# A change to a kernel

A Trainium2 kernel in raw Bass. Each change is traced through the code before it is run; then its result is given, and at the end why.

## The inputs

From the reference program:

~~~python
kernel_name = 'mk_seq_preln_d2_jaxref_r8_3b0ab9'
~~~

The reference program's inputs, by name, type and shape:

~~~text
L0_attn_x: float32 [8, 256, 256]
L0_attn_w_qkv: float32 [256, 768]
L0_attn_w_out: float32 [256, 256]
L0_attn_q_gamma: float32 [16]
L0_attn_k_gamma: float32 [16]
L0_ffn_router_w: float32 [16, 256]
L0_ffn_router_bias: float32 [16]
L0_ffn_Wu: float32 [16, 256, 128]
L0_ffn_Wg: float32 [16, 256, 128]
L0_ffn_Wd: float32 [16, 128, 256]
L0_ffn_Su: float32 [1, 256, 256]
L0_ffn_Sg: float32 [1, 256, 256]
L0_ffn_Sd: float32 [1, 256, 256]
L1_attn_w_q: float32 [256, 256]
L1_attn_w_kv: float32 [32, 256]
L1_attn_w_proj: float32 [256, 256]
L1_attn_b_proj: float32 [256]
L1_ffn_router_w: float32 [256, 32]
L1_ffn_router_bias: float32 [32]
L1_ffn_w_gate: float32 [32, 256, 128]
L1_ffn_w_up: float32 [32, 256, 128]
L1_ffn_w_down: float32 [32, 128, 256]
L1_ffn_sw_gate: float32 [256, 256]
L1_ffn_sw_up: float32 [256, 256]
L1_ffn_sw_down: float32 [256, 256]
~~~

## The kernel

This version passes the check below. Parts that the changes do not touch are left out, as marked.

~~~python
from contextlib import ExitStack, contextmanager
import math
import concourse.bass as bass
from concourse import mybir
F32 = mybir.dt.float32
F32R = mybir.dt.float32r
I32 = mybir.dt.int32
ALU = mybir.AluOpType
ACT = mybir.ActivationFunctionType
AX_X = mybir.AxisListType.X
P = 128
H = 256
FC = H // P
B, N = 8, 256
T = B * N
NT = T // P
TB = N // P
NH, HD = 16, 16
PAIRS = NH // 2
STK = 4 * HD
QUADS = PAIRS // 2
TRI = N + P
HV = 32
HALF_HEADS = NH // 2
# ... lines 25 to 32 left out
WCOLS = 2 * FC * P + H
BIG = 3.0e38
GROUPS, TOP_GROUPS, ROUTED_SCALE = 8, 4, 2.5
NPB = 4
EXPERTS = (16, 32)
TOPK = (2, 8)
PAD = 16
REGION = P + T
NOWHERE = 1 << 20
# ... lines 42 to 48 stand in the diff
    return T * TOPK[layer] // P + EXPERTS[layer] - 1
def ds(start, size):
    return bass.DynSlice(start, size)
def numbers(nc, engine, tab, first, end, b, top):
    if b % QUAD:
        return []
# ... lines 55 to 84 left out
def stage(nc, name):
    with semaphores(nc) as make, ExitStack() as ctx:
        psum = ctx.enter_context(nc.psum_tensor(name + "psum", [P, 8, 512], F32))
        yield make, psum, ctx.enter_context(nc.Block())
def passed(eng, sem):
    eng.sem_inc(sem, 1)
def split_passes(hi_a, lo_a, hi_b, lo_b):
    return ((hi_a, hi_b), (hi_a, lo_b), (lo_a, hi_b))
def prepare(nc, env, x_tiles, weights, rope, tri_dram):
# ... lines 94 to 97 left out
    with semaphores(nc) as make_sem, ExitStack() as ctx:
        mask = ctx.enter_context(nc.sbuf_tensor("setup_mask", [P, P], F32))
        head = ctx.enter_context(nc.sbuf_tensor("setup_head", [P, 2, NH], F32))
# ... lines 101 to 105 left out
        raws = [ctx.enter_context(nc.sbuf_tensor(f"raw{i}", w[1], F32)) for i, w in enumerate(weights)]
        loaded = [make_sem(f"weights_loaded{i}") for i in range(len(weights))]
        first_loaded = make_sem("first_loaded")
        rope_loaded = make_sem("rope_loaded")
        gamma_loaded = make_sem("gamma_loaded")
        tri_loaded = make_sem("tri_loaded")
        zeroed = make_sem("zeroed")
        hi_done = make_sem("weights_hi_done")
        lo_done = make_sem("weights_lo_done")
        made = make_sem("made")
        rounded = make_sem("rounded")
        tables_done = make_sem("tables_done")
        block = ctx.enter_context(nc.Block())
        @block.sync
        def _(sp):
            sp.dma_start(env["x"][:, 0:TB], x_tiles[:, 0:TB]).then_inc(first_loaded, 16)
            sp.dma_start(cs[:, 0], rope_c.rearrange("(t p) d -> p t d", p=P)).then_inc(rope_loaded, 16)
            sp.dma_start(cs[:, 1], rope_s.rearrange("(t p) d -> p t d", p=P)).then_inc(rope_loaded, 16)
            sp.dma_start(tri[:], tri_dram).then_inc(tri_loaded, 16)
            sp.dma_start(env["x"][:, TB:NT], x_tiles[:, TB:NT]).then_inc(env["x_loaded"], 16)
            sp.wait_ge(first_loaded, 16)
        @block.gpsimd
        def _(pool):
# ... lines 129 to 139 left out
            nc.gpsimd.affine_select(out=head[:], in_=head[:], compare_op=ALU.is_ge, fill=0.0, base=0,
                                    pattern=[[-STK, 2], [-2, NH]], channel_multiplier=1).then_inc(made, 1)
            pool.wait_ge(made, 2)
            nc.gpsimd.affine_select(out=head[:], in_=head[:], compare_op=ALU.is_ge, fill=0.0, base=1,
                                    pattern=[[STK, 2], [2, NH]], channel_multiplier=-1).then_inc(made, 1)
# ... lines 145 to 148 left out
        def _(act):
            for (dram, *_), raw, sem in zip(weights, raws, loaded):
                act.dma_start(raw[:], dram).then_inc(sem, 16)
            for (_, _, hi, _), raw, sem in zip(weights, raws, loaded):
# ... lines 153 to 155 left out
        def _(dve):
# ... lines 157 to 163 left out
            nc.vector.tensor_tensor(sel_head[:], head[:, 0].unsqueeze(2).to_broadcast([P, NH, P]),
                                    head[:, 1].unsqueeze(2).to_broadcast([P, NH, P]), ALU.add).then_inc(rounded, 1)
            for i, ((_, _, hi, lo), raw, sem) in enumerate(zip(weights, raws, loaded)):
# ... lines 167 to 184 left out
def attention(nc, env, layer, wts, shared_stage, front=None, ahead_of_moe=None):
# ... lines 186 to 190 left out
    multi = layer == 0
    NK = NH if multi else 1
    QK = (NH + NK) * HD
    VW = NK * HD
    groups = [(0, 4, False), (4, 4, False)] + ([(8, 4, True), (12, 4, True)] if multi else [(8, 1, True)])
    NG = len(groups)
    NF = TB * NG
    NQ, NV = 3, 4
    group_order = [0, 2, 4, 6, 1, 3, 5, 7] if multi else [0, 2, 3, 5, 1, 4]
    group_slots = ([], [], [0], [1], [2, 3], [4, 5], [6], [7]) if multi else ([], [], [0], [1], [2, 3], [4], [5], [])
    copy_slots = ([7], [], [], [0], [1], [2, 3], [4, 5], [6]) if multi else ([], [], [], [0], [1], [2, 3], [4], [5])
    rounds = range(-3, B + 3 if front is None else B + 4)
    def live(s):
        return 0 <= s < B
# ... lines 205 to 210 left out
    if ahead_of_moe is not None:
        moe_stats_at = {(B, 0): [0], (B, 1): [1], (B, 2): [2], (B, 4): [3], (B, 5): [4], (B, 6): [5], (B + 1, 0): [6],
                        (B + 2, 0): [7]}
        moe_rstd_at = {(B, 3): (0, 3), (B, 7): (3, 6), (B + 1, 0): (6, 7), (B + 2, 0): (7, 8)}
        moe_apply_at = {(B, 7): [0, 1], (B + 1, 0): [2], (B + 1, 1): [3], (B + 1, 2): [4], (B + 1, 3): [5],
                        (B + 1, 4): [6], (B + 2, 1): [7]}
        moe_pe = {(B + 1, 0): ["x0"], (B + 1, 1): ["x1", "l0"], (B + 1, 2): ["x2", "l1"], (B + 1, 4): ["l2", "x3"],
                  (B + 1, 6): ["x4", "l3"], (B + 1, 7): ["x5", "l4", "x6", "l5"], (B + 2, 0): ["l6"],
                  (B + 2, 2): ["x7"], (B + 2, 3): ["l7"]}
# ... lines 220 to 222 left out
    turns = [(name, i + lag) for i in rounds for name, lag in (
        [("maxT", -1)] + front_turn("chT", -4) + [("yT", 2)] + moe_turns(i, 0, 2) + front_turn("ranks", -4) + [("half1", -2)] + group_turns(0, 3)
# ... lines 225 to 227 left out
    place = {turn: n for n, turn in enumerate(turns)}
# ... lines 229 to 231 left out
    if front is not None:
        unit_pe = {(B + 1, 0): [("up", 0)], (B + 1, 2): [("up", 1)], (B + 1, 3): [("down", 0)], (B + 1, 5): [("down", 1)],
                   (B + 1, 7): [("up", 2)], (B + 2, 1): [("up", 3)], (B + 2, 2): [("down", 2)], (B + 2, 6): [("down", 3)]}
        unit_act = {(B + 1, 1): 0, (B + 1, 3): 1, (B + 2, 0): 2, (B + 2, 2): 3}
        unit_dve = {(B + 1, 1): [("keep", 0)], (B + 1, 3): [("keep", 1)], (B + 1, 4): [("add", 0)], (B + 1, 6): [("add", 1)],
                    (B + 2, 0): [("keep", 2)], (B + 2, 2): [("keep", 3)], (B + 2, 3): [("add", 2)], (B + 2, 7): [("add", 3)]}
        front["units_begun"] = 4
    exp_scale = HD ** -0.5 if multi else 1.0
    pre = f"a{layer}_"
    make_sem, psum, block = shared_stage
    with ExitStack() as ctx:
        def sb(name, shape, dt=F32):
            return ctx.enter_context(nc.sbuf_tensor(pre + name, shape, dt))
        def sem(name):
            return make_sem(pre + name)
# ... lines 247 to 254 left out
        else:
            m_rows, m_xT, m_logits = ahead_of_moe["rows"], ahead_of_moe["xT"], ahead_of_moe["logits"]
            held_rows, held_xT = m_rows[:].rearrange("p t n -> p (t n)"), m_xT[:].rearrange("p c n -> p (c n)")
            homes = {"qk_raw": (held_rows, 0), "rot_c": (held_rows, TB * QK), "rot_s": (held_rows, 2 * TB * QK),
                     "masked": (held_rows, 3 * TB * QK), "rotated": (held_xT, 0),
                     "sq": (held_xT, TB * QK), "y": (held_xT, 2 * TB * QK), "v0": (held_xT, 2 * TB * QK + TB * H)}
        def wide(name, shape):
            if name not in homes:
                return sb(name, shape)
# ... lines 264 to 290 stand in the diff
        o = sb("o", [P, TB, NH, HD])
        oT_hi = sb("oT_hi", [P, FC, N], F32R)
        oT_lo = sb("oT_lo", [P, FC, N], F32R)
        if ahead_of_moe is not None:
            m_stats = sb("m_stats", [P, NT, 6])
            m_mv = sb("m_mv", [P, NT, 2])
            m_var_eps = sb("m_var_eps", [P, NT])
            m_rstd = sb("m_rstd", [P, NT])
        if front is not None:
# ... lines 300 to 322 left out
            eligible = sb("eligible", [P, TB, E])
            replaced = sb("replaced", [P, TB, E])
            total = sb("total", [P, TB])
            chosen_r = sb("chosen_r", [P, TB, E], F32R)
            chosen_both = sb("chosen_both", [P, E])
            chT = sb("chT", [E, TB, P], F32R)
# ... lines 329 to 334 stand in the diff
        t_out = [sem(f"t_out{i}") for i in range(2)]
        y_ready = sem("y_ready")
        yT_ps = sem("yT_ps")
        yT_hi_done = sem("yT_hi_done")
        qk_ps = sem("qk_ps")
        v_ps = sem("v_ps")
# ... lines 341 to 352 left out
        max_done = sem("max_done")
        max_stacked = sem("max_stacked")
        maxT_ps = sem("maxT_ps")
        st_ps = sem("st_ps")
# ... lines 357 to 405 left out
        def table(tab, t, lo=0, hi=HD):
            return tab[:, t, :, lo:hi].unsqueeze(2).to_broadcast([P, 2, NH, hi - lo])
        def all_heads(ap, t):
            return ap[:, t, :].rearrange("p (h d) -> p h d", d=HD)
        def copy_group(copy, s, i):
# ... lines 411 to 413 left out
            cols = slice(t * P, (t + 1) * P)
            if is_key:
                at = first - PAIRS
                last = copy(kT[s % NQ][:, at:at + count, cols], src)
            else:
                last = copy(qT[s % NQ][:, first:first + count, cols], src)
            last.then_inc(t_out[bank(gs[i], s)], 1)
        def q_stack(t):
            return stack[:, t, 0:NH * STK].rearrange("p (h r d) -> p h r d", r=4, d=HD)
        def k_stack(t):
            if multi:
                return stack[:, t, NH * STK:].rearrange("p (h r s d) -> p h r s d", r=2, s=2, d=HD)
            return stack[:, t, NH * STK:].rearrange("p (c r s d) -> p c r s d", c=2, r=2, s=2, d=HD)
        def q_part(ap, t):
            return ap[:, t, 0:NH * HD].rearrange("p (h d) -> p h d", d=HD).unsqueeze(2).to_broadcast([P, NH, 2, HD])
        def k_part(ap, t):
            c = ap[:, t, NH * HD:QK]
            if multi:
                return c.rearrange("p (h d) -> p h d", d=HD).unsqueeze(2).to_broadcast([P, NH, 2, HD])
            return c.unsqueeze(1).unsqueeze(1).to_broadcast([P, 2, 2, HD])
        @block.tensor
        def _(pe):
            def proj_transpose(s):
                pe.wait_ge(y_ready, s + 1)
                turn_free(pe, "yT", s)
                for c in range(FC):
                    for t in range(TB):
                        last = nc.tensor.transpose(t_bank("yT", s)[:, c * N + t * P:c * N + (t + 1) * P],
                                                   y[:, t, c * P:(c + 1) * P], ident[:])
                last.then_inc(yT_ps, 1)
            def project(out, t, lo, hi, first):
                n = 0
                for c in range(FC):
                    for a, w in split_passes(yT_hi, yT_lo, wqkv_hi, wqkv_lo):
                        last = nc.tensor.matmul(out, a[:, c, t * P:(t + 1) * P], w[:, c, lo:hi],
                                                start=first and n == 0, stop=n == 3 * FC - 1,
# ... lines 450 to 452 left out
            def proj_qk(s, t):
                if t == 0:
                    turn_done(pe, "yT", s)
                    wait(pe, v_done if multi else raw_done, s if multi else TB * s)
# ... lines 457 to 459 left out
                cols = QK if multi else QK + VW
                project(ps_p[:, 0:cols], t, 0, cols, True).then_inc(qk_ps, 1)
            def proj_v(s):
                if not multi:
# ... lines 464 to 466 left out
                for t in range(TB):
                    last = project(ps_p[:, t * VW:(t + 1) * VW], t, QK, QK + VW, t == 0)
                last.then_inc(v_ps, 1)
            def proj_group(s, n):
                i = group_order[n]
                t, g = divmod(i, NG)
                first, count, _ = groups[g]
# ... lines 474 to 476 left out
                for k in range(count):
                    last = nc.tensor.transpose(t_bank(gs[i], s)[:, k * P:(k + 1) * P].bitcast(F32R),
                                               stack[:, t, (first + k) * P:(first + k + 1) * P], ident_r[:])
                last.then_inc(group_ps, 1)
            def half_rows(hh):
                return slice(hh * STK, (hh + 1) * STK)
            def keys(s, j, hh):
                return kT[s % NQ][half_rows(hh), j if multi else 0]
            def queries(s, j, hh):
                return qT[s % NQ][half_rows(hh), j]
            def scores(s, j):
                if j in (0, PAIRS // 2):
                    for i in group_order[0:4 if j == 0 else NF]:
                        turn_done(pe, gs[i], s)
                wait(pe, max_done, PAIRS * s + j)
                banks = [ring[:, hh] for hh in range(2)]
                for hh, out in enumerate(banks):
                    nc.tensor.matmul(out[:, 0:P], queries(s, j, hh)[:, 0:P], keys(s, j, hh)[:, 0:P],
                                     start=True, stop=False, skip_group_check=True)
                for hh, out in enumerate(banks):
                    last = nc.tensor.matmul(out[:, P:TRI], queries(s, j, hh)[:, P:N], keys(s, j, hh)[:, 0:N],
                                            start=False, stop=True, skip_group_check=True)
                last.then_inc(s_ps, 1)
            def transpose_maxima(s):
                pe.wait_ge(max_stacked, s + 1)
                turn_free(pe, "maxT", s)
                for i, t in enumerate((0, 1, 1)):
                    last = nc.tensor.transpose(t_bank("maxT", s)[:, i * P:(i + 1) * P].bitcast(F32R),
                                               max_stack[:, t].rearrange("p c h s -> p (c h s)"), ident_r[:])
                last.then_inc(maxT_ps, 1)
            def shifted_scores(s, j):
                if j == 0:
                    turn_done(pe, "maxT", s)
                wait(pe, exp_done, PAIRS * s + j)
                banks = [ring[:, 2 + hh] for hh in range(2)]
                for hh, out in enumerate(banks):
                    nc.tensor.matmul(out[:, 0:N], keys(s, j, hh)[:, 0:P], queries(s, j, hh)[:, 0:N],
                                     start=True, stop=False, skip_group_check=True)
                for hh, out in enumerate(banks):
                    nc.tensor.matmul(out[:, N:TRI], keys(s, j, hh)[:, P:N], queries(s, j, hh)[:, P:N],
                                     start=False, stop=False, skip_group_check=True)
                for hh, out in enumerate(banks):
                    last = nc.tensor.matmul(out[:, 0:TRI], sel_head[half_rows(hh), 2 * j + hh],
                                            maxT[half_rows(hh), 0:TRI], start=False, stop=True,
                                            skip_group_check=True)
                last.then_inc(st_ps, 1)
            def attend(s, i):
                pe.wait_ge(cut_done, PAIRS * s + 2 * i + 2)
                if i == 0 and multi:
# ... lines 526 to 530 left out
                col = N * (i % 2)
                quad = [(HV * n, 4 * i + n if multi else 0, probs[:, (2 * i + n // 2) % NPB, n % 2])
                        for n in range(4)]
                for row, vh, pr in quad:
                    nc.tensor.matmul(ps_av[row:row + HV, col:col + N], v[s % NV][:, 0, vh], pr[:, 0:N],
                                     start=col == 0, stop=False, skip_group_check=True)
                for row, vh, pr in quad:
                    last = nc.tensor.matmul(ps_av[row:row + HV, col + P:col + N], v[s % NV][:, 1, vh], pr[:, N:TRI],
# ... lines 539 to 549 left out
            def out_transpose(s):
# ... lines 551 to 553 left out
                for c in range(FC):
# ... lines 555 to 559 left out
            def out_project(s):
                turn_done(pe, "oT", s)
                pe.wait_ge(raw_done, TB * min(B, s + 5))
                if multi:
                    pe.wait_ge(v_done, min(B, s + 4))
# ... lines 565 to 640 left out
            for i in rounds:
                for j in range(PAIRS):
# ... lines 643 to 686 left out
                    for name, u in unit_pe.get((i, j), []):
                        if u == 0 and name == "up":
                            pe.wait_ge(shared_loaded, 16)
                            pe.wait_ge(exp_done, PAIRS * B)
                            pe.wait_ge(max_done, PAIRS * B)
                        front["units"][name](pe, u)
        @block.scalar
        def _(act):
# ... lines 695 to 702 left out
            def keep_qk(s, t):
                act.wait_ge(qk_ps, TB * s + t + 1)
                wait(act, rot_done, TB * (s - 1) + t + 1)
                if multi:
                    wait(act, ss_done, TB * (s - 1) + t + 1)
                    nc.scalar.activation(sq[:, t], ps_p[:, 0:QK], ACT.Square).then_inc(sq_done, 1)
# ... lines 709 to 711 left out
                nc.scalar.activation(qk_raw[:, t], ps_p[:, 0:QK], ACT.Copy).then_inc(raw_done, 1)
# ... lines 713 to 720 left out
            def stack_his(s, t):
                act.wait_ge(scaled if multi else rot_done, TB * s + t + 1)
# ... lines 723 to 731 left out
            def maxima(s):
                act.wait_ge(maxT_ps, s + 1)
                wait(act, st_ps, PAIRS * s)
                nc.scalar.activation(maxT[:], t_bank("maxT", s)[:, 0:TRI],
                                     ACT.Copy).then_inc(t_out[bank("maxT", s)], 1)
            def exponentials(s, j):
                act.wait_ge(st_ps, PAIRS * s + j + 1)
# ... lines 739 to 839 left out
        def _(dve):
            def ln_stats(s):
# ... lines 842 to 849 left out
                passed(dve, waited_dve)
# ... lines 851 to 915 left out
            def maxima(s, j):
                dve.wait_ge(s_ps, PAIRS * s + j + 1)
                wait(dve, max_done, PAIRS * s + j - 1)
# ... lines 919 to 925 left out
                last.then_inc(max_done, 1)
            def stack_maxima(s):
                dve_max.start(s)
                dve.wait_ge(max_done, PAIRS * (s + 1))
                wait(dve, maxT_ps, s)
                both = neg_max[:].unsqueeze(2).to_broadcast([P, TB, 2, NH])
                dve_max.inc(nc.vector.tensor_copy(max_stack[:, :, :, 0:NH, 0], both))
                dve_max.wait(dve)
                nc.vector.tensor_tensor(max_stack[:, :, :, 0:NH, 1], both, max_stack[:, :, :, 0:NH, 0].bitcast(F32),
                                        ALU.subtract).then_inc(max_stacked, 1)
                dve_max.end()
            def norm_half(s, half):
# ... lines 938 to 942 left out
                hs = slice(half * HALF_HEADS, (half + 1) * HALF_HEADS)
# ... lines 944 to 963 left out
            def front_stats(m):
# ... lines 965 to 971 left out
                passed(dve, waited_dve)
# ... lines 973 to 975 left out
            def route_groups(m):
                turn_done(dve, "logits", m)
                step(nc.vector.tensor_scalar(scores_sb[:], f_exp[:], 1.0, None, ALU.add))
                passed(dve, f_scored)
# ... lines 980 to 1073 left out
            nc.vector.memset(ahead[:, P:N], 0.0)
            for at in (0, N):
                nc.vector.tensor_copy(ahead[:, at:at + P], mask_r[:].bitcast(F32))
            nc.vector.memset(zero[:], 0.0).then_inc(constants, 1)
            dve.wait_ge(constants, 1 if front is None else 3)
            nc.vector.tensor_copy(max_stack[:].rearrange("p t c h s -> p (t c h s)"),
# ... lines 1080 to 1085 left out
            for i in rounds:
                for j in range(PAIRS):
# ... lines 1088 to 1135 left out
            dve.wait_ge(out_added, B)
        @block.sync
        def _(sp):
            if layer == 0:
                for dst, src in env["plain"]:
                    sp.dma_start(dst, src).then_inc(env["late_loaded"], 16)
                for n, E in enumerate(EXPERTS):
                    sp.dma_start(env["tables"][n].rearrange("(e r) n -> r e n", e=E)[0:P],
                                 env["empty"][:, 0:row_width(n)].unsqueeze(1).to_broadcast([P, E, row_width(n)])
                                 ).then_inc(env["late_loaded"], 16)
# ... lines 1146 to 1153 stand in the diff
            def ln_rstd(s):
                pool_ln.start(s)
                pool.wait_ge(var_ready, s + 1)
                wait(pool, y_ready, s)
                passed(pool, waited_pool)
                pool_ln.inc(nc.gpsimd.tensor_scalar(var_eps[:], mv[:, :, 1], LN_EPS, None, ALU.add))
# ... lines 1160 to 1168 left out
            def front_rstd(m):
# ... lines 1170 to 1172 left out
                passed(pool, waited_pool)
# ... lines 1174 to 1191 left out
            def turn_cos(s, t):
                pool.wait_ge(raw_done, TB * s + t + 1)
                if multi:
                    wait(pool, scaled, TB * (s - 1) + t + 1)
                passed(pool, waited_pool)
                if multi:
                    pool_rot.inc(nc.gpsimd.tensor_tensor(head_view(rot_c, t), head_view(qk_raw, t), table(tab_c, t),
                                                         ALU.mult))
                else:
                    pool_rot.inc(nc.gpsimd.tensor_tensor(rot_c[:, t], qk_raw[:, t], tab_c[:, t], ALU.mult))
            def turn_sin(s, t):
                half = HD // 2
                for a, b in ((0, half), (half, 0)):
                    if multi:
                        last = nc.gpsimd.tensor_tensor(head_view(rot_s, t)[:, :, :, a:a + half],
                                                       head_view(qk_raw, t)[:, :, :, b:b + half],
                                                       table(tab_s, t, a, a + half), ALU.mult)
                    else:
                        last = nc.gpsimd.tensor_tensor(all_heads(rot_s, t)[:, :, a:a + half],
                                                       all_heads(qk_raw, t)[:, :, b:b + half],
                                                       all_heads(tab_s, t)[:, :, a:a + half], ALU.mult)
                pool_rot.inc(last)
            def turn_sum(s, t):
                if not multi:
                    wait(pool, stack_lo, TB * (s - 1) + t + 1)
                pool_rot.wait(pool)
                nc.gpsimd.tensor_tensor((rot_c if multi else rotated)[:, t], rot_c[:, t], rot_s[:, t],
                                        ALU.add).then_inc(rot_done, 1)
            def moe_rstd(first, end):
                tiles = slice(TB * first, TB * end)
# ... lines 1222 to 1228 left out
            def cut(s, j):
                pool.wait_ge(exp_done, PAIRS * s + j + 1)
                passed(pool, waited_pool)
# ... lines 1232 to 1237 left out
            scattered = 0
            for i in rounds:
                for j in range(PAIRS):
# ... lines 1241 to 1254 left out
                            turn_sin(i + 2, 1)
                        if j == 7:
                            turn_sum(i + 2, 1)
                            pool_rot.end()
                    if live(i - 1):
                        cut(i - 1, j)
# ... lines 1261 to 1267 stand in the diff
                            scatter_rows(nc, front, layer, scattered)
                            scattered += 1
            if front is not None:
                front["scattered_count"] = scattered
def shared_units(nc, env, make_sem, psum, ctx, ws, xT):
    x = env["x"]
    U1, U2, D = 0, P, 4 * P
    act_out = [ctx.enter_context(nc.sbuf_tensor(f"u_act_out{i}", [P, BLK], F32)) for i in range(2)]
    hid = [ctx.enter_context(nc.sbuf_tensor(f"u_hid{i}", [P, BLK], F32)) for i in range(2)]
    a_ps, b_ps, act_done, hid_done, down_ps, added = (
        make_sem("u_" + name) for name in ("a_ps", "b_ps", "act_done", "hid_done", "down_ps", "added"))
# ... lines 1279 to 1281 left out
    def up(pe, u):
        blk, half = divmod(u, 2)
        p, tokens = u % 2, slice(blk * BLK, (blk + 1) * BLK)
        wait(pe, added, u - 1)
        for at, bank, done in ((U1, 2 * p, a_ps), (U2, 2 * p + 1, b_ps)):
            for c in range(FC):
                last = nc.tensor.matmul(psum[:, bank], ws[:, half, 2 * c * P + at:2 * c * P + at + P],
                                        xT[:, c, tokens], start=c == 0, stop=c == FC - 1)
# ... lines 1290 to 1347 left out
def scatter_rows(nc, front, layer, n):
    t, k = divmod(n, TOPK[layer])
    nc.gpsimd.indirect_dma_start(
        out=front["table"][:, :],
        out_offset=bass.IndirectOffsetOnAxis(ap=front["place_at"][:, t, k:k + 1], axis=0),
        in_=front["rows"][:, t], in_offset=None).then_inc(front["scattered"][n % IN_FLIGHT], 16)
def dispatch(nc, env, layer, moe, dram, shared_stage, ctx, ready):
    x, tab, wres = env["x"], env["tab"], env["wres"]
# ... lines 1356 to 1358 left out
    rows, w_all, w_shared = dram["rows"], dram["experts"], dram["shared"]
    E, K, RW, NB = EXPERTS[layer], TOPK[layer], row_width(layer), block_count(layer)
    pre = f"d{layer}_"
# ... lines 1362 to 1365 left out
    before = const[0:E, NT + E + 2:NT + E + 2 + E]
    block_row = const[0:E, NT + 2 * E + 2:NT + 2 * E + 2 + NB]
    U1, U2, D = 0, P, 4 * P
    make_sem, psum, block = shared_stage
    def sb(name, shape, dt=F32):
        return ctx.enter_context(nc.sbuf_tensor(pre + name, shape, dt))
    def sem(name):
        return make_sem(pre + name)
# ... lines 1374 to 1396 left out
    wres_loaded = sem("wres_loaded")
# ... lines 1398 to 1409 left out
    scattered = [sem(f"scattered{i}") for i in range(2)]
# ... lines 1411 to 1417 left out
    front = {"wres_loaded": wres_loaded, "wres_count": 64, "tab_done": tab_done, "scattered": scattered}
    @block.sync
    def _(sp):
        sp.dma_start(ws[:], w_shared.rearrange("h p n -> p h n")).then_inc(shared_loaded, 16)
        for q in range(4):
            part = slice(q * E // 4, (q + 1) * E // 4)
            sp.dma_start(wres[:, part], w_all[part].rearrange("e p n -> p e n")).then_inc(wres_loaded, 16)
    @block.gpsimd
    def _(pool):
        pool.wait_ge(rows_done, 1)
        pool.wait_ge(placed, 1)
        for t in range(NT):
            for k in range(K):
                n = t * K + k
                wait(pool, scattered[n % 2], 16 * (n // 2))
                nc.gpsimd.indirect_dma_start(
                    out=rows[:, :], out_offset=bass.IndirectOffsetOnAxis(ap=place_at[:, t, k:k + 1], axis=0),
                    in_=X[:, t], in_offset=None).then_inc(scattered[n % 2], 16)
    @block.tensor
    def _(pe):
        def up(i):
            half, blk = divmod(i, NBLK)
            p, tokens = i % 2, slice(blk * BLK, (blk + 1) * BLK)
# ... lines 1441 to 1443 left out
            for at, ps, done in ((U1, ps_a[p], a_ps), (U2, ps_b[p], b_ps)):
                for c in range(FC):
                    last = nc.tensor.matmul(ps[:], ws[:, half, 2 * c * P + at:2 * c * P + at + P],
                                            xT[:, c, tokens], start=c == 0, stop=c == FC - 1)
# ... lines 1448 to 1488 left out
    def _(act):
# ... lines 1490 to 1496 left out
    def _(dve):
# ... lines 1498 to 1557 left out
def finish(nc, env, layer, moe, dram, shared_stage, front):
    x, ident, tab, wres = env["x"], env["ident"], env["tab"], env["wres"]
    ones_r = env["ones_r"]
    const, cum = moe["const"], front["cum"]
    w_all = dram["experts"]
    E, K, NB = EXPERTS[layer], TOPK[layer], block_count(layer)
    pre = f"d{layer}_"
    expert_col = const[0:E, NT + E:NT + E + 1]
    region_col = const[0:E, NT + E + 1:NT + E + 2]
    before = const[0:E, NT + E + 2:NT + E + 2 + E]
    block_row = const[0:E, NT + 2 * E + 2:NT + 2 * E + 2 + NB]
    make_sem, psum, block = shared_stage
    placed, wres_loaded, units, begun = front["placed"], front["wres_loaded"], front["units"], front["units_begun"]
    with ExitStack() as ctx:
        def sb(name, shape, dt=F32):
            return ctx.enter_context(nc.sbuf_tensor(pre + name, shape, dt))
        def sem(name):
            return make_sem(pre + name)
# ... lines 1576 to 1589 left out
        first_ps = sem("first_ps")
        lists_done = sem("lists_done")
        tab_ps = sem("tab_ps")
        tab_done = sem("tab_done")
        chain = Chain(sem("chain"), 1000)
        front["tab_done"] = tab_done
# ... lines 1596 to 1604 stand in the diff
                pool.wait_ge(placed, n // (TB * K) + 1)
                wait(pool, front["scattered"][n % IN_FLIGHT], 16 * (n // IN_FLIGHT))
                scatter_rows(nc, front, layer, n)
        @block.tensor
        def _(pe):
            def count():
                pe.wait_ge(placed, B)
                nc.tensor.matmul(ps_l[0:E, 0:2], cum[:], ones_r[:, 0:2], start=True, stop=True,
                                 skip_group_check=True).then_inc(count_ps, 1)
            def first():
                pe.wait_ge(blocks_done, 1)
                nc.tensor.matmul(ps_l[0:E, 8:9], before, blocks[:], start=True, stop=True,
# ... lines 1617 to 1632 left out
        def _(act):
# ... lines 1634 to 1636 left out
        def _(dve):
# ... lines 1638 to 1665 left out
def expert_blocks(nc, env, layer, dram, shared_stage, begun, out=None, front=None):
    x, ident, tab, wres = env["x"], env["ident"], env["tab"], env["wres"]
    rows, parts = dram["rows"], dram["parts"]
    E, K, RW, NB = EXPERTS[layer], TOPK[layer], row_width(layer), block_count(layer)
    NX, NY, NC = 11, 4, 3 if front is None else 4
    D = 4 * P
    pre = f"e{layer}_"
    make_sem, psum, block = shared_stage
    with ExitStack() as ctx:
        def sb(name, shape, dt=F32):
            return ctx.enter_context(nc.sbuf_tensor(pre + name, shape, dt))
        def sem(name):
            return make_sem(pre + name)
# ... lines 1679 to 1709 left out
        def _(sp):
            at = []
            sp.wait_ge(begun["tab_done"], 1)
            for landed in begun["scattered"]:
                sp.wait_ge(landed, 16 * K * NT // len(begun["scattered"]))
            for b in range(NB):
                at += numbers(nc, mybir.EngineType.SP, tab, NB, NB, b, E * REGION - P)
                wait(sp, x_ps, b - NX + 1)
                wait(sp, y_done, b - NX + 1)
                sp.dma_start(xg[b % NX][:], rows[ds(at.pop(0), P)]).then_inc(x_loaded[b % NX], 16)
            for i in range(NY):
                sp.wait_ge(stored[i], 16 * len(range(i, NB, NY)))
            for t in range(NT):
                wait(sp, summed, t - NC + 1)
                sp.dma_start(yk[t % NC][:, 0:K * H], parts[t * P * K:(t + 1) * P * K].rearrange("(p k) n -> p (k n)", k=K)
                             ).then_inc(yk_loaded[t % NC], 16)
        @block.tensor
        def _(pe):
            def turn(b):
                loaded(pe, b)
                wait(pe, xT_done, b - 1)
                for c in range(FC):
# ... lines 1732 to 1734 left out
            def up(b, e):
                pe.wait_ge(xT_done, b + 1)
                wait(pe, hid_done, b - 1)
                for c in range(FC):
                    last = nc.tensor.matmul(ps_u[b % 2][:, 0:2 * P], xT[b % 2][:, c * P:(c + 1) * P],
                                            wres[:, ds(e, 1), 2 * c * P:2 * (c + 1) * P].rearrange("p a n -> p (a n)"),
                                            start=c == 0, stop=c == FC - 1)
# ... lines 1742 to 1746 left out
            def down(b, e):
                pe.wait_ge(hT_done, b + 1)
                wait(pe, y_done, b - 1)
                nc.tensor.matmul(ps_y[b % 2][:, 0:H], hT[b % 2][:],
                                 wres[:, ds(e, 1), D:D + H].rearrange("p a n -> p (a n)"),
# ... lines 1752 to 1756 left out
            pe.wait_ge(begun["wres_loaded"], begun["wres_count"])
# ... lines 1758 to 1770 left out
        def _(act):
# ... lines 1772 to 1792 left out
            if out is not None:
                result = out.rearrange("b (t p) n -> p (b t) n", p=P)
                for q in range(4):
                    tiles = slice(q * NT // 4, (q + 1) * NT // 4)
# ... lines 1797 to 1800 left out
        def _(dve):
# ... lines 1802 to 1823 left out
            for t in range(NT):
                part = yk[t % NC]
                dve.wait_ge(yk_loaded[t % NC], 16 * (t // NC + 1))
                n = K * H // 2
                while n >= H:
                    sums.inc(nc.vector.tensor_tensor(part[:, 0:n], part[:, 0:n], part[:, n:2 * n], ALU.add))
                    sums.wait(dve)
                    n //= 2
                nc.vector.tensor_tensor(x[:, t], part[:, 0:H], x[:, t], ALU.add).then_inc(summed, 1)
            dve.wait_ge(summed, NT)
        @block.gpsimd
        def _(pool):
# ... lines 1836 to 1843 left out
def layers(nc, a, out):
    with ExitStack() as ctx:
        def sb(name, shape, dt=F32, to=ctx):
            return to.enter_context(nc.sbuf_tensor(name, shape, dt))
        env = {
            "x": sb("x", [P, NT, H]), "ident": sb("ident", [P, P]), "half_neg": sb("half_neg", [P, 1]),
            "tri_r": sb("tri_r", [P, P], F32R), "ones_r": sb("ones_r", [P, P], F32R),
            "tab": sb("tab", [1, 2 * max(block_count(layer) for layer in range(2))], I32),
        }
        dram = [{
            "rows": nc.dram_tensor(f"rows{layer}", (E * REGION, row_width(layer)), F32).ap(),
            "parts": nc.dram_tensor(f"parts{layer}", (T * TOPK[layer], H), F32).ap(),
            "experts": a[f"experts{layer}"], "shared": a[f"shared{layer}"],
        } for layer, E in enumerate(EXPERTS)]
        plain = []
        moe = []
        for layer, E in enumerate(EXPERTS):
            cols = a[f"moe_const{layer}"].shape[1]
            m = {"router": sb(f"router{layer}", [P, FC, E]), "router_bias": sb(f"router_bias{layer}_sb", [P, E]),
# ... lines 1863 to 1867 left out
        env["x_loaded"] = ctx.enter_context(nc.semaphore("x_loaded"))
        env["late_loaded"] = ctx.enter_context(nc.semaphore("late_loaded"))
# ... lines 1870 to 1872 left out
        env["sel_head"] = sb("sel_head", [P, NH, P], F32R, attn1)
        wts, weights = [{}, {}], []
        wts[1]["bias"] = sb("bias", [P, H], F32, attn1)
        for layer, to in ((1, attn1), (0, attn0)):
            if layer == 0:
                shared = {"rows": sb("m_rows", [P, NT, row_width(0)], F32, moe0), "xT": sb("m_xT", [P, FC, T], F32, moe0),
# ... lines 1879 to 1884 left out
            for name, cols in (("qkv", 3 * H if layer == 0 else H + 2 * HD), ("out", H)):
                hi, lo = (sb(f"{name}{layer}_{part}", [P, FC, cols], F32R, to) for part in ("hi", "lo"))
                w[name + "_hi"], w[name + "_lo"] = hi, lo
                weights.insert(0 if name == "qkv" and layer == 0 else 1 if layer == 0 else len(weights),
                               (a[f"{name}{layer}"].rearrange("(c p) n -> p c n", p=P), [P, FC, cols], hi, lo))
# ... lines 1890 to 1900 left out
        with nc.sbuf_tensor("wres0", [P, EXPERTS[0], WCOLS], F32) as wres:
            env["wres"] = wres
# ... lines 1903 to 1907 left out
        with ExitStack() as late:
            front = {"rows": sb("f_rows", [P, NT, row_width(1)], F32, late), "xT": sb("f_xT", [P, FC, T], F32, late),
                     "place_at": sb("f_place_at", [P, NT, 8], I32, late), "cum": sb("f_cum", [P, E], F32R, late),
                     "router": moe[1]["router"], "router_bias": moe[1]["router_bias"], "const": moe[1]["const"],
                     "table": dram[1]["rows"],
                     "scattered": [late.enter_context(nc.semaphore(f"scattered{i}")) for i in range(IN_FLIGHT)],
                     "ws": sb("f_ws", [P, 2, WCOLS], F32, late), "w_shared": dram[1]["shared"]}
            env["wres"] = nc.alloc_sbuf_tensor_at("wres1", [P, E, WCOLS], F32,
                                                  offset=nc.sbuf_usable_end // 32 * 32 - 4 * E * WCOLS)
# ... lines 1917 to 1923 stand in the diff
                    finish(nc, env, 1, moe[1], dram[1], joined, front)
                expert_blocks(nc, env, 1, dram[1], joined, front, out, front)
        attn1.close()
def position_tables():
    import numpy as np
    f = np.float32
    inv = (f(1.0) / f(10000.0) ** (np.arange(0, HD, 2, dtype=f) / f(HD))).astype(f)
    pos = np.arange(N, dtype=f)
# ... lines 1932 to 1936 left out
    power = ((pos - N // 2) / f(64)).astype(f)
    scale = (base[None, :] ** power[:, None]).astype(f)
    scale = np.concatenate([scale, scale], -1)
    both = np.stack([scale, (f(1.0) / scale).astype(f)], 1) * f(HD ** -0.5)
    xpos = [(a[:, None] * both).astype(f) for a in (cos, sin)]
    xpos = [np.concatenate([np.tile(a[:, 0], (1, NH)), a[:, 1]], -1) for a in xpos]
    return {"rope_cos": cos, "rope_sin": sin, "xpos_cos": xpos[0], "xpos_sin": xpos[1]}
def expert_layout(first, second, down):
    import numpy as np
    e = first.shape[0]
    up = np.stack([w.reshape(e, FC, P, P).transpose(0, 2, 1, 3) for w in (first, second)], 3)
    return np.ascontiguousarray(np.concatenate([up.reshape(e, P, 2 * FC * P), down], -1))
def shared_layout(first, second, down):
    import numpy as np
    def halves(w):
        return np.stack([w[:, :P], w[:, P:]])
    return expert_layout(halves(first), halves(second), down.reshape(2, P, H))
def place_constants(layer):
    import numpy as np
    E, K, NB = EXPERTS[layer], TOPK[layer], block_count(layer)
# ... lines 1957 to 1964 left out
def kernel(L0_attn_x, L0_attn_w_qkv, L0_attn_w_out, L0_attn_q_gamma, L0_attn_k_gamma, L0_ffn_router_w,
# ... lines 1966 to 1991 left out
    out = nc.dram_tensor("out_0", (B, N, H), mb.dt.float32, kind="ExternalOutput").ap()
# ... lines 1993 to 1995 left out
~~~

## The check

Each version is built for the chip and then run in the instruction-level simulator with its race detector on. The run must end, and the outputs must be finite and agree with the reference within bounds. A version can fail by a data race, a semaphore race, a deadlock, NaN or inf, wrong values, a read of memory that it has not written, or a refusal by the build. The simulator fills memory that was never written with NaN and refuses most reads of bytes that still belong to an earlier tile. The race detector takes semaphore waits and drains, with what follows from them, as order. Queue order serves between TensorE's matmuls and transposes, except in the row-tile case below; on another engine it does not order a compute instruction's write after an earlier compute instruction's read, whatever the distance. It also counts as data races, when nothing orders them, two engines on one PSUM bank and 32-partition quadrant, reads included; two matmuls from different row tiles of one tiling mode into one bank and quadrant; and two Pool instructions in which different Q7 cores both read or both write the same 16 partitions, the cores being counted from each operand's start partition. A wait on an engine's compute instruction covers its earlier compute instructions. Most reads of SBUF or PSUM bytes last written under another tensor's name are refused, padding included.

## Change 1, to the kernel above

~~~diff
--- before.py
+++ after.py
@@ -42,7 +42,7 @@
 QUAD = 4
 IN_FLIGHT = 4
 NU = 2 * NBLK
-LATE_EXPERTS = 26
+FREE_EXPERTS, LAST_EXPERTS = 26, 5
 def row_width(layer):
     return H + 2 * EXPERTS[layer]
 def block_count(layer):
@@ -264,27 +264,9 @@
             home, at = homes[name]
             flat, names = home[:, at:at + math.prod(shape[1:])], "abc"[:len(shape) - 1]
             return flat.rearrange(f"p ({' '.join(names)}) -> p {' '.join(names)}", **dict(zip(names, shape[1:])))
-        yT_hi = sb("yT_hi", [P, FC, N], F32R)
-        y = wide("y", [P, TB, H])
-        yT_lo = sb("yT_lo", [P, FC, N], F32R)
-        if multi:
-            sq = wide("sq", [P, TB, QK])
-            ss, ss_eps, rs, rs_step = (sb(name, [P, TB, NH + NK]) for name in ("ss", "ss_eps", "rs", "rs_step"))
-        qk_raw = wide("qk_raw", [P, TB, QK])
-        rot_c = wide("rot_c", [P, TB, QK])
-        rot_s = wide("rot_s", [P, TB, QK])
-        rotated = wide("rotated", [P, TB, QK])
-        pieces = NH // 2 + (NK // 2 if multi else 1)
-        stack = sb("stack", [P, TB, pieces * P], F32R)
-        qT = [sb(f"qT{i}", [P, PAIRS, N], F32R) for i in range(NQ)]
-        kT = [sb(f"kT{i}", [P, PAIRS if multi else 1, N], F32R) for i in range(NQ)]
         zero = sb("zero", [P, 1])
         v = [wide(f"v{i}", [P, TB, NK, HV]) for i in range(NV)]
-        ahead = sb("ahead", [P, TRI])
-        masked = wide("masked", [P, 2, 2, TRI])
         neg_max = sb("neg_max", [P, TB, NH])
-        max_stack = sb("max_stack", [P, TB, 2, 2 * NH, 2], F32R)
-        maxT = sb("maxT", [P, TRI], F32R)
         probs = sb("probs", [P, NPB, 2, TRI])
         av_sb = [sb(f"av_sb{i}", [P, 2, N]) for i in range(2)]
         recip = sb("recip", [P, 2, TB, HALF_HEADS])
@@ -329,6 +311,24 @@
             base_r = sb("base_r", [P, TB, E], F32R)
             places = sb("place", [P, TB, E])
             place_top = sb("place_top", [P, TB, 8])
+        yT_hi = sb("yT_hi", [P, FC, N], F32R)
+        y = wide("y", [P, TB, H])
+        yT_lo = sb("yT_lo", [P, FC, N], F32R)
+        if multi:
+            sq = wide("sq", [P, TB, QK])
+            ss, ss_eps, rs, rs_step = (sb(name, [P, TB, NH + NK]) for name in ("ss", "ss_eps", "rs", "rs_step"))
+        qk_raw = wide("qk_raw", [P, TB, QK])
+        rot_c = wide("rot_c", [P, TB, QK])
+        rot_s = wide("rot_s", [P, TB, QK])
+        rotated = wide("rotated", [P, TB, QK])
+        pieces = NH // 2 + (NK // 2 if multi else 1)
+        stack = sb("stack", [P, TB, pieces * P], F32R)
+        qT = [sb(f"qT{i}", [P, PAIRS, N], F32R) for i in range(NQ)]
+        kT = [sb(f"kT{i}", [P, PAIRS if multi else 1, N], F32R) for i in range(NQ)]
+        ahead = sb("ahead", [P, TRI])
+        masked = wide("masked", [P, 2, 2, TRI])
+        max_stack = sb("max_stack", [P, TB, 2, 2 * NH, 2], F32R)
+        maxT = sb("maxT", [P, TRI], F32R)
         m_E = EXPERTS[0]
         ring, ps_av, ps_p = psum[:, 0:4], psum[:, 4], psum[:, 5]
         ps_t = [psum[:, 6 + i] for i in range(2)]
@@ -1146,8 +1146,16 @@
             sp.wait_ge(env["late_loaded"], 16 * env["late_count"])
             if front is not None:
                 sp.dma_start(front["ws"][:], front["w_shared"].rearrange("h p n -> p h n")).then_inc(shared_loaded, 16)
-                sp.dma_start(env["wres"][:, LATE_EXPERTS:], front["w_experts"][LATE_EXPERTS:].rearrange("e p n -> p e n")
+                sp.dma_start(env["wres"][:, FREE_EXPERTS:], front["w_experts"][FREE_EXPERTS:].rearrange("e p n -> p e n")
                              ).then_inc(front["wres_loaded"], 16)
+                sp.wait_ge(st_ps, PAIRS * B)
+                sp.wait_ge(max_done, PAIRS * B)
+                ahead_of = 5 * TB * TOPK[layer]
+                for e in range(FREE_EXPERTS - 1, LAST_EXPERTS - 1, -1):
+                    sp.wait_ge(front["scattered"][ahead_of % IN_FLIGHT], 16 * (ahead_of // IN_FLIGHT + 1))
+                    sp.dma_start(env["wres"][:, e], front["w_experts"][e]).then_inc(front["wres_loaded"], 16)
+                    ahead_of += 2
+                front["landed"] = ahead_of
                 front["placed"] = f_placed
         @block.gpsimd
         def _(pool):
@@ -1261,7 +1269,7 @@
                     if (i, j) in moe_rstd_at:
                         moe_rstd(*moe_rstd_at[i, j])
                     if front is not None and (i, j) >= (4, 3):
-                        for _ in range(2 if i <= B else 1):
+                        for _ in range(2):
                             m = scattered // (TB * TOPK[layer])
                             if scattered % (TB * TOPK[layer]) == 0:
                                 pool.wait_ge(f_placed, m + 1)
@@ -1596,9 +1604,8 @@
         @block.sync
         def _(sp):
             sp.wait_ge(placed, B)
-            for q in range(2):
-                part = slice(q * LATE_EXPERTS // 2, (q + 1) * LATE_EXPERTS // 2)
-                sp.dma_start(wres[:, part], w_all[part].rearrange("e p n -> p e n")).then_inc(wres_loaded, 16)
+            sp.dma_start(wres[:, 0:LAST_EXPERTS], w_all[0:LAST_EXPERTS].rearrange("e p n -> p e n")
+                         ).then_inc(wres_loaded, 16)
         @block.gpsimd
         def _(pool):
             for n in range(front["scattered_count"], K * NT):
@@ -1917,7 +1924,7 @@
             front["w_experts"] = dram[1]["experts"]
             with stage(nc, "s2_") as joined:
                 make_sem, psum, _ = joined
-                front["wres_loaded"], front["wres_count"] = make_sem("wres_loaded"), 16 * 3
+                front["wres_loaded"], front["wres_count"] = make_sem("wres_loaded"), 16 * (2 + FREE_EXPERTS - LAST_EXPERTS)
                 with ExitStack() as held:
                     front["units"] = shared_units(nc, env, make_sem, psum, held, front["ws"], front["xT"])
                     attention(nc, env, 1, wts[1], joined, front)
~~~

### Trace

1. The hunks in order.
- Constants: `LATE_EXPERTS = 26` becomes `FREE_EXPERTS, LAST_EXPERTS = 26, 5`.
- Attention allocation: `yT_hi` to `stack`, `qT`, `kT`, `ahead`, `masked`, `max_stack` and `maxT` move behind the other SBUF tensors. `zero`, `v`, `neg_max`, `probs` and the front's tensors now lie lower.
- Attention SP: after experts 26..31, it waits on `st_ps`, `max_done` and a sequence of `front["scattered"]` values, and makes one DMA per expert 25..5.
- Attention Pool: always two scatters per turn.
- `finish` SP: one DMA for experts 0..4.
- `wres_count` becomes `16 * (2 + 26 - 5)`.

2. Address arithmetic. `WCOLS` = 2·2·128+256 = 768, so an expert takes 3072 bytes per partition and `wres1` takes 98304. Experts 26..31 are the top 18432 bytes, and experts 5..25 the 64512 below. The moved tensors for layer 1 (QK = 272, pieces = 9) are yT_hi 2048, y 2048, yT_lo 2048, four rotation buffers 8704, stack 9216, qT 24576, kT 3072, ahead 1536, masked 6144, max_stack 1024 and maxT 1536. The sum is 61952 if none has a home elsewhere. The layer 1 `homes` are left out. The sum does not grow, since this is only a reordering. The moved group is 2560 bytes shorter than 21 experts. Whether a few bytes of `places` or `place_top` fall in expert 5 depends on the allocation's end, which cannot be formed from the printed lines.

3. Are the moved tensors dead at the new DMAs? `st_ps` reaches 64 with `shifted_scores(7, 7)`, PE's last reader of `kT`, `qT` and `maxT`. A wait on that instruction covers earlier PE ones, such as `transpose_maxima` and the stack transposes. The Pool rotation and ACT stacking feed those transposes. `masked` belongs to DVE's maxima by its size, with `ahead` laid out as that mask, and `max_done` ≥ 64 covers it. `cut` on Pool has hidden operands, but the `probs` layout needs its mask at columns 0:P and N:TRI, not where `ahead` has zeros and mask. The printed lines show no later reader.

4. Experts 0..4 in `finish` are written after `sp.wait_ge(placed, B)`. The low neighbours are the front's tensors and the attention outputs, whose last use comes before the last placement. The old code wrote 0..25 after this same wait. No printed line reads them later.

5. `wres_loaded` count. One DMA for 26..31, 21 for 25..5 and one for 0..4 make 23, and 16·23 = 368 = 16·(2+21). PE waits for the whole sum, so completion order does not matter there. Each new operand, `env["wres"][:, e]` from `[P, WCOLS]` in DRAM, is an ordinary DMA into SBUF.

6. Pool count. Scatters begin at (4, 3): 5 turns in round 4, then 8 in each of rounds 5..11, so 61 turns and 122 scatters. That is below K·NT = 128, and `finish` issues 122..127. With 16 scatters per 8 turns, scatter 16m comes at turn 8m, which is (4+m, 3), and waits `f_placed` ≥ m+1. For m=0 that is (4,3) and for m=7 it is (11,3). The first rounds already had this alignment, and the front trails by a fixed lag of four rounds, so m=7 has the same relative position. The unit work ends in round 10. No cycle shows.

7. Does SP hang? `ahead_of` starts at 5·2·8 = 80 and runs 80, 82, ..., 120. The last wait is `scattered[0] >= 16 * 31`. Scatter 120 is the 31st on semaphore 0 and is issued at (11, 7). `shared_loaded` is issued before these waits, so the units are not held back. All waits can be met.

8. What does each wait mean? For e=25, SP waits `scattered[0] >= 16 * 21 = 336`, meant for scatter 80. The next scatter on semaphore 0 is 84, which Pool issues two turns later. Question: does Pool hold 84 until 80 has landed? The attention loop reads `for _ in range(2):`, `m = scattered // (TB * TOPK[layer])`, a wait on `f_placed` when `scattered % 16 == 0`, then `scatter_rows(nc, front, layer, scattered)`. The line numbers are contiguous, 1261 to 1267 in the diff with the scatter right after. There is no wait on `front["scattered"]`. `scatter_rows` itself only issues the DMA. The form with the guard, `wait(pool, front["scattered"][n % IN_FLIGHT], 16 * (n // IN_FLIGHT))`, stands in `finish` and, with two semaphores, in `dispatch`, but not here.

9. So 80 and 84 can be in flight on one semaphore, with 76 and earlier too. The Trainium skill's DMA page says that two DMAs in flight sharing one semaphore let the later one's engine completions fill the earlier one's count, and that completion is not FIFO in general. Could some other edge order 84 after 80? Pool's waits in the attention are on engine work (such as `exp_done`, `f_placed`, rotation), none of which depends on a scatter's landing, since the table is read only in `expert_blocks`. None does. The value 336 can be reached by increments of 80 or of 84.

10. Did earlier waits have this weakness? In `finish` the first guarded scatter was 98, waiting on semaphore 2 for 16·24. The scatters on it were 2, 6, ..., 94, exactly 24, so that was the full sum. Now 122 waits semaphore 2 for 16·30, scatters 2..118, again the full sum. `expert_blocks` waits for 16·8·16/4 = 512 = 16·32 per semaphore, all of them. Only the new SP waits ask for a partial sum: 336 of 496 on semaphore 0 during the attention, with later increments unordered.

11. Middle and last trips. e=15 gives `ahead_of` = 100: semaphore 0 ≥ 416, with 104 to 120 unguarded behind it. For e=5, `ahead_of` = 120 on semaphore 0 is the last attention scatter there. Scatter 124 in `finish` waits 16·31 first, so that trip is clean. `ahead_of` = 118 on semaphore 2 ≥ 480 is also clean, as 122 is guarded. The earlier trips are not.

12. Weighing. Deadlock, counts and space close. Liveness rests on step 3, with a small unformed overlap at expert 5. The data moved does not depend on which scatter meets the wait, so values would stay right, but the check judges the semaphore itself. The fault found is the partial wait on semaphores with several unguarded DMAs outstanding, first at 336 on `scattered[0]`. The forecast is a semaphore race. The remaining doubt is whether the detector takes one queue's DMA increments as ordered.

Verdict before the run: it fails with a semaphore race (chance of passing: 36 in 100).

### Result

The version failed with a semaphore race.

~~~text
SemaphoreRace: SP (I-13140) waits for semaphore $102 scattered0 >= 336, which can be met by Pool (I-13480) (incremented it to 16), Pool (I-13511) (incremented it to 32), Pool (I-13536) (incremented it to 48), Pool (I-13565) (incremented it to 64), Pool (I-13586) (incremented it to 80), Pool (I-13617) (incremented it to 96), Pool (I-13642) (incremented it to 112), Pool (I-13671) (incremented it to 128), Pool (I-13692) (incremented it to 144), Pool (I-13712) (incremented it to 160), Pool (I-13732) (incremented it to 176), Pool (I-13761) (incremented it to 192), Pool (I-13782) (incremented it to 208), Pool (I-13802) (incremented it to 224), Pool (I-13822) (incremented it to 240), Pool (I-13851) (incremented it to 256), Pool (I-13872) (incremented it to 272), Pool (I-13892) (incremented it to 288), Pool (I-13912) (incremented it to 304), Pool (I-13933) (incremented it to 320), Pool (I-13946)
~~~

## Trying a fix

Steps 8 to 11 found it: SP (I-13140) waits for `scattered0` ($102) >= 336, scatter 80's count, while nothing holds Pool's scatter 84 until 80 lands. The message is cut after Pool (I-13946). The guard from `finish` must stand before the attention's `scatter_rows`; that orders every later partial wait too.

~~~diff
--- before.py
+++ after.py
@@ -1274,4 +1274,5 @@
                             if scattered % (TB * TOPK[layer]) == 0:
                                 pool.wait_ge(f_placed, m + 1)
+                            wait(pool, front["scattered"][scattered % IN_FLIGHT], 16 * (scattered // IN_FLIGHT))
                             scatter_rows(nc, front, layer, scattered)
                             scattered += 1
~~~

Scatter n is now issued only after the n // 4 earlier scatters on its semaphore have landed, so an uncounted increment follows all those that an SP wait counted. No scatter's landing depends on a later instruction, so no deadlock is added, and the counts stay. The main remaining risk is a data race that the first fault hid: a moved tensor with a left-out reader, or front tensors under experts 25 to 5. It weighs moderately. Chance of passing: 72 in 100.

The patched version passed the check.

The run confirms that the guard removes the race and that no deadlock, data race or refusal stood behind it; the patched version was not run on a chip. The patch cures the fault, with more order than needed: SP's partial waits use semaphores 0 and 2, whose uncounted scatters begin at 84 and 86, yet scatters from 4 on wait. It gives up having several scatters in flight on one semaphore; each semaphore now has one at most.

## Why change 1 failed

The rule is on the Trainium skill's DMA page: with two DMAs in flight on one semaphore, an intermediate count does not say which has landed. Among DMAs in flight on one semaphore, an uncounted increment is safe only when ordered after the wait or after the counted increments. Before the change, the printed waits on `scattered` asked for the full sum issued so far, so the unguarded attention loop did no harm.

On a chip the wait can pass early, but these DMAs load weights that do not depend on scattered rows, after `st_ps` and `max_done`. By the printed lines only their timing would change; this is not run.

The trace in hindsight. The forecast was right, and by the real cause. Steps 8 and 9 decided it.

One step is false in part. Step 3 says the `probs` layout needs its mask at 0:P and N:TRI, "not where `ahead` has zeros and mask". The loop `for at in (0, N)` copies the mask into exactly 0:P and N:TRI, so the argument does not rule out a read of `ahead` by `cut`.

Recounted and right: 61952 bytes, 23 DMAs, 122 scatters, 336 of 496. The result settles step 12's doubt: increments from one Pool queue do not count as ordered. Step 2's overlap, step 3's hidden operands and step 4's last uses rested on left-out lines; the patched version passed with the same layout, so the check found no fault in them.

To carry over. When a change adds a wait for a partial count on a DMA semaphore, check that each later DMA on that semaphore is ordered after the wait, or is issued only after the counted ones have landed. A guard in one loop does not cover another loop that raises the same semaphore.
